# A change to a kernel

A Trainium2 kernel in raw Bass. Each change is traced through the code before it is run; then its result is given, and at the end why.

## The inputs

The reference program's inputs, by name, type and shape:

~~~text
r_dense_x: float32 [2048, 128]
ids: int32 [2048, 26]
tbl_0: float32 [1250, 128]
tbl_1: float32 [125000, 128]
tbl_2: float32 [1000, 128]
tbl_3: float32 [1000, 128]
tbl_4: float32 [12500, 128]
tbl_5: float32 [1250, 128]
tbl_6: float32 [12500, 128]
tbl_7: float32 [12500, 128]
tbl_8: float32 [1250, 128]
tbl_9: float32 [1250, 128]
tbl_10: float32 [12500, 128]
tbl_11: float32 [12500, 128]
tbl_12: float32 [1250, 128]
tbl_13: float32 [12500, 128]
tbl_14: float32 [1000, 128]
tbl_15: float32 [1000, 128]
tbl_16: float32 [12500, 128]
tbl_17: float32 [1000, 128]
tbl_18: float32 [12500, 128]
tbl_19: float32 [1250, 128]
tbl_20: float32 [1250, 128]
tbl_21: float32 [1250, 128]
tbl_22: float32 [1000, 128]
tbl_23: float32 [1000, 128]
tbl_24: float32 [1250, 128]
tbl_25: float32 [1000, 128]
W_top1: float32 [479, 512]
b_top1: float32 [512]
W_top2: float32 [512, 256]
b_top2: float32 [256]
W_top3: float32 [256, 1]
~~~

## The kernel

This version passes the check below.

~~~python
from contextlib import ExitStack
import numpy as np
import concourse.bass as bass
from concourse import mybir
F32 = mybir.dt.float32
F32R = mybir.dt.float32r
I32 = mybir.dt.int32
ALU = mybir.AluOpType
ACT = mybir.ActivationFunctionType
P = 128
D = 128
TABLES = 26
F = TABLES + 1
FPAD = 32
HID1, HID2 = 512, 256
HALF = 2 * P
KEPT = 6
CHUNKS, VROWS = 8, 125
PAIRS = KEPT // 2
GATHERED = TABLES - KEPT
TURN = 4
TURNS = GATHERED // TURN
ROWS_IN = 16 * TURN
Z_COLS = [(1, 8), (9, 6), (15, 6), (21, 6)]
Z_WIDTH = 8
GROUP = 4
BATCH = 8
BATCHES = P // GROUP // BATCH
RECTS = [(0, 2, 3, 5), (0, 5, 3, 8), (1, 0, 3, 11), (1, 3, 3, 14), (2, 0, 3, 18), (2, 3, 3, 20),
         (3, 0, 3, 24), (3, 3, 3, 26), (0, 0, 2, 2)]
RECT_AT = [sum(r[3] for r in RECTS[:n]) for n in range(len(RECTS))]
ZP_ROWS = [P, P, RECT_AT[-1], D]
ZP_CHUNKS = len(ZP_ROWS)
USES = 4 * TURNS + 2 * PAIRS
TURN_USE = [2, 8, 15, 21]
PAIR_USE = [[0, 1, 7], [13, 14, 20]]
MLP_OUTS = HID1 // P + HID2 // P + 1
def turn_use(i, r):
    return TURN_USE[r % 4] + USES * (r // 4)
def pair_use(a, p):
    return PAIR_USE[a % 2][p] + USES * (a // 2)
def bass_dlrm_tower(nc, dense_t, ids_gathered, ids_kept, gathered, kept, w1, b1, w2, b2, w3, out):
    B = ids_gathered.shape[0]
    LOOPS = B // P // 4
    with ExitStack() as ctx:
        def sb(name, shape, dt=F32):
            return ctx.enter_context(nc.sbuf_tensor(name, shape, dt))
        def pb(name, shape):
            return ctx.enter_context(nc.psum_tensor(name, shape, F32))
        def sem(name):
            return ctx.enter_context(nc.semaphore(name))
        ident = sb("ident", [P, P])
        nought, turnstile = sb("nought", [P, 1]), sb("turnstile", [P, 4])
        row_int, row_no = sb("row_int", [P, CHUNKS], I32), sb("row_no", [P, CHUNKS])
        table_hi = sb("table_hi", [VROWS, KEPT, CHUNKS, D], F32R)
        table_lo = sb("table_lo", [VROWS, KEPT, CHUNKS, D], F32R)
        ids_now = sb("ids_now", [P, 4, GATHERED], I32)
        rows = sb("rows", [P, 4, GATHERED, D])
        ids_row = sb("ids_row", [P, 2, KEPT, HALF], I32)
        hot = sb("hot", [P, 2, CHUNKS, HALF], F32R)
        stage = [sb(f"stage{i}", [P, KEPT + 1, HALF]) for i in range(2)]
        feat = [sb(f"feat{i}", [P, P, FPAD]) for i in range(2)]
        z = [sb(f"z{i}", [P, Z_WIDTH, HALF]) for i in range(2)]
        zp = [sb(f"zp{i}", [P, ZP_CHUNKS, HALF]) for i in range(2)]
        w1_sb = sb("w1_sb", [P, ZP_CHUNKS, HID1])
        w2_sb = sb("w2_sb", [P, HID1 // P, HID2])
        w3_sb = sb("w3_sb", [P, HID2 // P])
        b1_sb = sb("b1_sb", [P, HID1 // P])
        b2_sb = sb("b2_sb", [P, HID2 // P])
        hid1 = sb("hid1", [P, HID1 // P, HALF])
        hid2 = sb("hid2", [P, HID2 // P, HALF])
        y = sb("y", [1, HALF])
        ps_feat = [pb(f"ps_feat{i}", [P, 512]) for i in range(2)]
        ps_gram = [pb(f"ps_gram{i}", [P, BATCH, P]) for i in range(2)]
        ps_mlp = [pb(f"ps_mlp{i}", [P, 512]) for i in range(2)]
        constants_set = sem("constants_set")
        ident_ready = sem("ident_ready")
        row_no_ready = sem("row_no_ready")
        pads_ready = sem("pads_ready")
        weights_landed = sem("weights_landed")
        table_landed = [sem(f"table_landed{n}") for n in range(KEPT)]
        hi_ready, lo_ready = sem("hi_ready"), sem("lo_ready")
        ids_landed = [sem(f"ids_landed{r}") for r in range(4)]
        rows_landed = [[sem(f"rows_landed{r}_{n}") for n in range(TURNS)] for r in range(4)]
        passed = sem("passed")
        ids_row_landed = [sem(f"ids_row_landed{a}") for a in range(2)]
        dense_landed = [sem(f"dense_landed{a}") for a in range(2)]
        hot_built = sem("hot_built")
        hot_used = sem("hot_used")
        turned = sem("turned")
        emptied = [sem("emptied0"), sem("emptied1")]
        staged_used = sem("staged_used")
        gram_done = sem("gram_done")
        z_copied = [sem("z_copied0"), sem("z_copied1")]
        packed = [sem("packed0"), sem("packed1")]
        mlp_done = sem("mlp_done")
        mlp_copied = sem("mlp_copied")
        y_written = sem("y_written")
        y_free = sem("y_free")
        block = ctx.enter_context(nc.Block())
        PACK_IN = 16 * (len(RECTS) + 1)
        def lent(n):
            if n < 4:
                return z[n // 2][0:VROWS, 4 * (n % 2):4 * (n % 2 + 1), :].rearrange("p c d -> p (c d)")
            return rows[0:VROWS, 3, CHUNKS * (n - 4):CHUNKS * (n - 3), :].rearrange("p c d -> p (c d)")
        @block.sync
        def _(sp):
            def load_ids(at, r):
                sp.dma_start(ids_now[:, r, :], ids_gathered[bass.ds(at, P), :]).then_inc(ids_landed[r], 16)
            def load_half(at, a):
                sp.dma_start(ids_row[:, a, :, :], ids_kept[:, bass.ds(at, HALF)].partition_broadcast(P)
                             ).then_inc(ids_row_landed[a], 16)
            def load_dense(at, a):
                sp.dma_start(stage[a][:, KEPT, :], dense_t[:, bass.ds(at, HALF)]).then_inc(dense_landed[a], 16)
            def pack(i, a):
                for e in range(2):
                    sp.wait_ge(z_copied[e], BATCHES // 2 * (4 * i + 2 * a + 2))
                for (q, c, width, height), at in zip(RECTS, RECT_AT):
                    sp.dma_start(zp[a][at:at + height, 0:width, :],
                                 z[a][FPAD * q:FPAD * q + height, c:c + width, :]).then_inc(packed[a], 16)
                sp.dma_start(zp[a][:, ZP_CHUNKS - 1, :], dense_t[:, bass.ds((2 * i + a) * HALF, HALF)]
                             ).then_inc(packed[a], 16)
            def load_table(n):
                sp.dma_start(lent(n), kept[n].rearrange("(p c) d -> p (c d)", c=CHUNKS)
                             ).then_inc(table_landed[n], 16)
            load_ids(0, 0)
            for n in range(4):
                load_table(n)
            load_half(0, 0)
            for n in range(4, KEPT):
                load_table(n)
            load_ids(P, 1)
            load_dense(0, 0)
            load_half(HALF, 1)
            load_ids(2 * P, 2)
            load_dense(HALF, 1)
            load_ids(3 * P, 3)
            sp.dma_start(w1_sb[:], w1).then_inc(weights_landed, 16)
            sp.dma_start(w2_sb[:], w2.rearrange("(k p) m -> p k m", p=P)).then_inc(weights_landed, 16)
            sp.dma_start(w3_sb[:], w3).then_inc(weights_landed, 16)
            sp.dma_start(b1_sb[:], b1).then_inc(weights_landed, 16)
            sp.dma_start(b2_sb[:], b2).then_inc(y_free, 16)
            with sp.Fori(0, LOOPS - 1) as i:
                for a in range(2):
                    sp.wait_ge(hot_built, KEPT * (2 * i + a + 1))
                    load_half((2 * i + a + 2) * HALF, a)
                    for r in range(2 * a, 2 * a + 2):
                        for n in range(TURNS):
                            sp.wait_ge(rows_landed[r][n], ROWS_IN * (i + 1))
                        load_ids((4 * i + r + 4) * P, r)
                    sp.wait_ge(staged_used, 2 * (2 * i + a + 1))
                    load_dense((2 * i + a + 2) * HALF, a)
                    pack(i, a)
            pack(LOOPS - 1, 0)
            pack(LOOPS - 1, 1)
        @block.gpsimd
        def _(pool):
            def gather(i, r):
                pool.wait_ge(ids_landed[r], 16 * (i + 1))
                nc.gpsimd.tensor_tensor(turnstile[:, r:r + 1], nought[:], nought[:], ALU.add).then_inc(passed, 1)
                for n in range(TURNS):
                    for f in range(TURN * n, TURN * (n + 1)):
                        nc.gpsimd.indirect_dma_start(
                            rows[:, r, f, :], None, gathered[f],
                            bass.IndirectOffsetOnAxis(ap=ids_now[:, r, f:f + 1], axis=0),
                        ).then_inc(rows_landed[r][n], 16)
            nc.gpsimd.iota(row_int[:], [[1, CHUNKS]], base=0, channel_multiplier=CHUNKS).then_inc(row_no_ready, 1)
            pool.wait_ge(constants_set, 2)
            nc.gpsimd.affine_select(out=ident[:], in_=ident[:], compare_op=ALU.not_equal, fill=1.0, base=0,
                                    pattern=[[-1, P]], channel_multiplier=1).then_inc(ident_ready, 1)
            for r in range(4):
                if r == 3:
                    pool.wait_ge(hi_ready, KEPT)
                    pool.wait_ge(lo_ready, KEPT)
                gather(0, r)
            with pool.Fori(1, LOOPS) as i:
                for r in range(4):
                    pool.wait_ge(turned, TURNS * (4 * i + r - 3))
                    pool.wait_ge(passed, 4 * i + r)
                    gather(i, r)
        def emptied_before(use, i, bank):
            return USES // 2 * i + (use - bank + 1) // 2
        @block.tensor
        def _(pe):
            def bank_free(use, i):
                if use >= 2 or not isinstance(i, int) or i > 0:
                    pe.wait_ge(emptied[use % 2], emptied_before(use, i, use % 2))
            def turn(i, r):
                for n in range(TURNS):
                    use = turn_use(i, r) + n
                    pe.wait_ge(rows_landed[r % 4][n], ROWS_IN * (i + r // 4 + 1))
                    bank_free(use, i)
                    for k in range(TURN):
                        mm = nc.tensor.transpose(ps_feat[use % 2][:, k * P:(k + 1) * P],
                                                 rows[:, r % 4, TURN * n + k, :], ident[:])
                    mm.then_inc(turned, 1)
            def look_up(i, a, p):
                use = pair_use(a, p)
                bank_free(use, i)
                for k in range(2):
                    pe.wait_ge(hot_built, KEPT * (2 * i + a) + 2 * p + k + 1)
                    for c in range(CHUNKS):
                        for table in (table_hi, table_lo):
                            mm = nc.tensor.matmul(ps_feat[use % 2][:, k * HALF:(k + 1) * HALF],
                                                  table[:, 2 * p + k, c, :], hot[0:VROWS, k, c, :],
                                                  start=(c == 0 and table is table_hi),
                                                  stop=(c == CHUNKS - 1 and table is table_lo))
                    mm.then_inc(hot_used, 1)
            def products(i, r, ms):
                if ms[0] == 0:
                    for e in range(2):
                        pe.wait_ge(emptied[e], emptied_before(turn_use(i, r) + TURNS, i, e))
                    pe.wait_ge(staged_used, 4 * i + r + 1)
                x = feat[r % 2]
                for m in ms:
                    b = BATCHES * r + m
                    if b >= 2 or not isinstance(i, int) or i > 0:
                        pe.wait_ge(z_copied[b % 2], BATCHES * 2 * i + b // 2)
                    for c in range(BATCH):
                        s = GROUP * (BATCH * m + c)
                        mm = nc.tensor.matmul(
                            ps_gram[b % 2][:, c, 0:GROUP * F],
                            x[:, s:s + GROUP, :].rearrange("d s f -> d (s f)"),
                            x[:, s:s + GROUP, 0:F], start=True, stop=True)
                    mm.then_inc(gram_done, 1)
            def layer1(i, a, ns):
                u = MLP_OUTS * (a % 2)
                if ns[0] == 0:
                    pe.wait_ge(packed[a % 2], PACK_IN * (i + a // 2 + 1))
                for n in ns:
                    if n >= 1:
                        pe.wait_ge(mlp_copied, MLP_OUTS * (2 * i + a) + n - 1)
                    for c, height in enumerate(ZP_ROWS):
                        mm = nc.tensor.matmul(ps_mlp[(u + n) % 2][:, 0:HALF], w1_sb[0:height, c, n * P:(n + 1) * P],
                                              zp[a % 2][0:height, c, :], start=(c == 0), stop=(c == ZP_CHUNKS - 1))
                    mm.then_inc(mlp_done, 1)
            def layer2(i, a):
                u = MLP_OUTS * (a % 2) + HID1 // P
                pe.wait_ge(mlp_copied, MLP_OUTS * (2 * i + a) + HID1 // P)
                for n in range(HID2 // P):
                    for c in range(HID1 // P):
                        mm = nc.tensor.matmul(ps_mlp[(u + n) % 2][:, 0:HALF], w2_sb[:, c, n * P:(n + 1) * P],
                                              hid1[:, c, :], start=(c == 0), stop=(c == HID1 // P - 1))
                    mm.then_inc(mlp_done, 1)
            def layer3(i, a):
                u = MLP_OUTS * (a % 2) + MLP_OUTS - 1
                pe.wait_ge(mlp_copied, MLP_OUTS * (2 * i + a) + MLP_OUTS - 1)
                for c in range(HID2 // P):
                    mm = nc.tensor.matmul(ps_mlp[u % 2][0:1, 0:HALF], w3_sb[:, c:c + 1], hid2[:, c, :],
                                          start=(c == 0), stop=(c == HID2 // P - 1))
                mm.then_inc(mlp_done, 1)
            def half(i, a, before, after):
                turn(i, 2 * a + 1)
                products(i, 2 * a, [0, 1])
                if after:
                    look_up(i, a + 1, 0)
                products(i, 2 * a, [2, 3])
                if before:
                    layer1(i, a - 1, [0, 1])
                if after:
                    look_up(i, a + 1, 1)
                    turn(i, 2 * a + 2)
                if before:
                    layer1(i, a - 1, [2, 3])
                products(i, 2 * a + 1, [0, 1])
                if after:
                    look_up(i, a + 1, 2)
                if before:
                    layer2(i, a - 1)
                products(i, 2 * a + 1, [2, 3])
                if before:
                    layer3(i, a - 1)
            pe.wait_ge(ident_ready, 1)
            pe.wait_ge(hi_ready, KEPT)
            pe.wait_ge(lo_ready, KEPT)
            look_up(0, 0, 0)
            look_up(0, 0, 1)
            turn(0, 0)
            look_up(0, 0, 2)
            half(0, 0, False, True)
            pe.wait_ge(weights_landed, 16 * 4)
            with pe.Fori(0, LOOPS - 1) as i:
                half(i, 1, True, True)
                half(i, 2, True, True)
            last = LOOPS - 1
            half(last, 1, True, False)
            layer1(last, 1, [0, 1, 2, 3])
            layer2(last, 1)
            layer3(last, 1)
        def copy_products(eng, copy, ms, i, r):
            for m in ms:
                b = BATCHES * r + m
                eng.wait_ge(gram_done, BATCHES * 4 * i + b + 1)
                s = P * (r % 2) + GROUP * BATCH * m
                for j in range(GROUP):
                    for q, (g, width) in enumerate(Z_COLS):
                        at = F * j + g
                        last = copy(
                            z[r // 2 % 2][FPAD * q:FPAD * (q + 1), 0:width, s + j:s + GROUP * BATCH:GROUP],
                            ps_gram[b % 2][FPAD * j:FPAD * (j + 1), :, at:at + width].rearrange("p b c -> p c b"))
                last.then_inc(z_copied[b % 2], 1)
        @block.scalar
        def _(act):
            copy = nc.scalar.copy
            def stage_pair(i, a, p):
                use = pair_use(a, p)
                act.wait_ge(hot_used, KEPT * (2 * i + a) + 2 * p + 2)
                if a >= 2:
                    act.wait_ge(staged_used, 2 * (2 * i + a - 1))
                copy(stage[a % 2][:, 2 * p:2 * p + 2, :], ps_feat[use % 2][:].rearrange("d (f s) -> d f s", f=2)
                     ).then_inc(emptied[use % 2], 1)
            def copy_turned(i, r):
                for n in range(TURNS):
                    use = turn_use(i, r) + n
                    act.wait_ge(turned, TURNS * (4 * i + r) + n + 1)
                    copy(feat[r % 2][:, :, TURN * n:TURN * (n + 1)].rearrange("d s f -> d f s"),
                         ps_feat[use % 2][:].rearrange("d (f s) -> d f s", f=TURN)).then_inc(emptied[use % 2], 1)
            def results(i, a, layer, ns):
                hid, bias, first = [(hid1, b1_sb, 0), (hid2, b2_sb, HID1 // P)][layer - 1]
                for n in ns:
                    act.wait_ge(mlp_done, MLP_OUTS * (2 * i + a) + first + n + 1)
                    nc.scalar.activation(hid[:, n, :], ps_mlp[(MLP_OUTS * (a % 2) + first + n) % 2][:, 0:HALF],
                                         ACT.Relu, bias=bias[:, n:n + 1]).then_inc(mlp_copied, 1)
            def store_y(i, a):
                act.wait_ge(mlp_done, MLP_OUTS * (2 * i + a + 1))
                act.wait_ge(y_free, 16 * (2 * i + a + 1))
                copy(y[:], ps_mlp[(MLP_OUTS * (a % 2) + MLP_OUTS - 1) % 2][0:1, 0:HALF]).then_inc(mlp_copied, 1)
                act.wait_ge(mlp_copied, MLP_OUTS * (2 * i + a + 1))
                act.dma_start(out[bass.ds((2 * i + a) * HALF, HALF), :].rearrange("b o -> o b"), y[:]
                              ).then_inc(y_free, 16)
            def half(i, a, before, after):
                copy_turned(i, 2 * a + 1)
                copy_products(act, copy, [0], i, 2 * a)
                if after:
                    stage_pair(i, a + 1, 0)
                copy_products(act, copy, [2], i, 2 * a)
                if before:
                    results(i, a - 1, 1, [0, 1])
                if after:
                    stage_pair(i, a + 1, 1)
                    copy_turned(i, 2 * a + 2)
                if before:
                    results(i, a - 1, 1, [2, 3])
                copy_products(act, copy, [0], i, 2 * a + 1)
                if after:
                    stage_pair(i, a + 1, 2)
                if before:
                    results(i, a - 1, 2, [0, 1])
                copy_products(act, copy, [2], i, 2 * a + 1)
                if before:
                    store_y(i, a - 1)
            for n in range(KEPT):
                act.wait_ge(table_landed[n], 16)
                copy(table_hi[:, n, :, :].rearrange("p c d -> p (c d)"), lent(n)).then_inc(hi_ready, 1)
            act.wait_ge(lo_ready, KEPT)
            act.wait_ge(pads_ready, 2)
            stage_pair(0, 0, 0)
            stage_pair(0, 0, 1)
            copy_turned(0, 0)
            stage_pair(0, 0, 2)
            half(0, 0, False, True)
            act.wait_ge(weights_landed, 16 * 4)
            with act.Fori(0, LOOPS - 1) as i:
                half(i, 1, True, True)
                half(i, 2, True, True)
            last = LOOPS - 1
            half(last, 1, True, False)
            results(last, 1, 1, [0, 1, 2, 3])
            results(last, 1, 2, [0, 1])
            store_y(last, 1)
            act.wait_ge(y_free, 16 * (2 * LOOPS + 1))
        @block.vector
        def _(dve):
            copy = nc.vector.tensor_copy
            def build_pair(i, a, p):
                if p == 0:
                    dve.wait_ge(ids_row_landed[a % 2], 16 * (i + a // 2 + 1))
                for k in range(2):
                    if a > 0 or p > 0:
                        dve.wait_ge(hot_used, KEPT * (2 * i + a) + 2 * (p - 1) + k + 1)
                    for c in range(CHUNKS):
                        op = nc.vector.tensor_scalar(hot[0:VROWS, k, c, :], ids_row[0:VROWS, a % 2, 2 * p + k, :],
                                                     row_no[0:VROWS, c:c + 1], None, ALU.is_equal)
                    op.then_inc(hot_built, 1)
            def take_staged(i, r):
                h = r // 2
                for e in range(2):
                    dve.wait_ge(emptied[e], emptied_before(pair_use(h, PAIRS - 1) + 1, i, e))
                dve.wait_ge(dense_landed[h % 2], 16 * (i + h // 2 + 1))
                copy(feat[r % 2][:, :, GATHERED:F].rearrange("d s f -> d f s"),
                     stage[h % 2][:, :, P * (r % 2):P * (r % 2) + P]).then_inc(staged_used, 1)
            def half(i, a, after):
                take_staged(i, 2 * a + 1)
                if after:
                    build_pair(i, a + 1, 0)
                copy_products(dve, copy, [1], i, 2 * a)
                if after:
                    build_pair(i, a + 1, 1)
                copy_products(dve, copy, [3], i, 2 * a)
                if after:
                    build_pair(i, a + 1, 2)
                copy_products(dve, copy, [1], i, 2 * a + 1)
                if after:
                    take_staged(i, 2 * a + 2)
                copy_products(dve, copy, [3], i, 2 * a + 1)
            nc.vector.memset(ident[:], 0.0).then_inc(constants_set, 1)
            nc.vector.memset(nought[:], 0.0).then_inc(constants_set, 1)
            for x in feat:
                nc.vector.memset(x[:, :, F:FPAD], 0.0).then_inc(pads_ready, 1)
            dve.wait_ge(row_no_ready, 1)
            copy(row_no[:], row_int[:]).then_inc(row_no_ready, 1)
            for n in range(KEPT):
                dve.wait_ge(hi_ready, n + 1)
                nc.vector.tensor_tensor(table_lo[:, n, :, :].rearrange("p c d -> p (c d)"), lent(n),
                                        table_hi[:, n, :, :].rearrange("p c d -> p (c d)").bitcast(F32),
                                        ALU.subtract).then_inc(lo_ready, 1)
            dve.wait_ge(row_no_ready, 2)
            build_pair(0, 0, 0)
            build_pair(0, 0, 1)
            build_pair(0, 0, 2)
            take_staged(0, 0)
            half(0, 0, True)
            with dve.Fori(0, LOOPS - 1) as i:
                half(i, 1, True)
                half(i, 2, True)
            half(LOOPS - 1, 1, False)
def lay_out_w1(w1, order):
    w = np.zeros((P, ZP_CHUNKS, w1.shape[1]), w1.dtype)
    i, j = np.triu_indices(F, k=1)
    row = np.full((F, F), -1)
    row[i, j] = row[j, i] = np.arange(len(i))
    for (q, first, width, height), at in zip(RECTS, RECT_AT):
        for c in range(width):
            g = Z_COLS[q][0] + first + c
            n = min(g, height)
            w[at:at + n, c] = w1[row[order[:n], order[g]]]
    w[:, ZP_CHUNKS - 1] = w1[len(i):]
    return w
def kernel(**inputs):
    import concourse.bacc as bacc
    from concourse.bass_utils import run_bass_kernel_spmd
    x = {k: np.asarray(v) for k, v in inputs.items()}
    tables = [x[f"tbl_{f}"] for f in range(TABLES)]
    kept = [f for f in range(TABLES) if len(tables[f]) == CHUNKS * VROWS][:KEPT]
    gathered = [f for f in range(TABLES) if f not in kept]
    order = np.array(gathered + kept + [TABLES])
    arrays = {"in_dense_t": np.ascontiguousarray(x["r_dense_x"].T)}
    arrays["in_ids_gathered"] = np.ascontiguousarray(x["ids"][:, gathered])
    arrays["in_ids_kept"] = np.ascontiguousarray(x["ids"][:, kept].T)
    for f in range(TABLES):
        arrays[f"in_tbl_{f}"] = tables[f]
    arrays["in_w1"] = lay_out_w1(x["W_top1"], order)
    arrays["in_b1"] = np.ascontiguousarray(x["b_top1"].reshape(-1, P).T)
    arrays["in_w2"] = x["W_top2"]
    arrays["in_b2"] = np.ascontiguousarray(x["b_top2"].reshape(-1, P).T)
    arrays["in_w3"] = np.ascontiguousarray(x["W_top3"].reshape(-1, P).T)
    nc = bacc.Bacc("TRN2", target_bir_lowering=False, num_devices=1)
    aps = {k: nc.dram_tensor(k, a.shape, mybir.dt.from_np(a.dtype), kind="ExternalInput").ap()
           for k, a in arrays.items()}
    out = nc.dram_tensor("out_y", (x["ids"].shape[0], 1), F32, kind="ExternalOutput").ap()
    bass_dlrm_tower(nc, aps["in_dense_t"], aps["in_ids_gathered"], aps["in_ids_kept"],
                    [aps[f"in_tbl_{f}"] for f in gathered], [aps[f"in_tbl_{f}"] for f in kept],
                    aps["in_w1"], aps["in_b1"], aps["in_w2"], aps["in_b2"], aps["in_w3"], out)
    r = run_bass_kernel_spmd(nc, [arrays], core_ids=[0])
    return r.results[0]["out_y"]
~~~

## The check

Each version is built for the chip and then run in the instruction-level simulator with its race detector on. The run must end, and the outputs must be finite and agree with the reference within bounds. A version can fail by a data race, a semaphore race, a deadlock, NaN or inf, wrong values, a read of memory that it has not written, or a refusal by the build. The simulator fills memory that was never written with NaN and refuses most reads of bytes that still belong to an earlier tile. The race detector takes semaphore waits and drains, with what follows from them, as order. Queue order serves between TensorE's matmuls and transposes, except in the row-tile case below; on another engine it does not order a compute instruction's write after an earlier compute instruction's read, whatever the distance. It also counts as data races, when nothing orders them, two engines on one PSUM bank and 32-partition quadrant, reads included; two matmuls from different row tiles of one tiling mode into one bank and quadrant; and two Pool instructions in which different Q7 cores both read or both write the same 16 partitions, the cores being counted from each operand's start partition. A wait on an engine's compute instruction covers its earlier compute instructions. Most reads of SBUF or PSUM bytes last written under another tensor's name are refused, padding included.

## Change 1, to the kernel above

~~~diff
--- before.py
+++ after.py
@@ -32,13 +32,13 @@
 ZP_ROWS = [P, P, RECT_AT[-1], D]
 ZP_CHUNKS = len(ZP_ROWS)
 USES = 4 * TURNS + 2 * PAIRS
-TURN_USE = [2, 8, 15, 21]
-PAIR_USE = [[0, 1, 7], [13, 14, 20]]
+TURN_USE = [3, 9, 16, 22]
+PAIR_USE = [[-5, 1, 2], [8, 14, 15]]
 MLP_OUTS = HID1 // P + HID2 // P + 1
 def turn_use(i, r):
     return TURN_USE[r % 4] + USES * (r // 4)
 def pair_use(a, p):
-    return PAIR_USE[a % 2][p] + USES * (a // 2)
+    return 0 if (a, p) == (0, 0) else PAIR_USE[a % 2][p] + USES * (a // 2)
 def bass_dlrm_tower(nc, dense_t, ids_gathered, ids_kept, gathered, kept, w1, b1, w2, b2, w3, out):
     B = ids_gathered.shape[0]
     LOOPS = B // P // 4
@@ -250,32 +250,30 @@
                                           start=(c == 0), stop=(c == HID2 // P - 1))
                 mm.then_inc(mlp_done, 1)
             def half(i, a, before, after):
+                turn(i, 2 * a)
+                if after:
+                    look_up(i, a + 1, 0)
+                products(i, 2 * a, [0, 1])
+                if before:
+                    layer1(i, a - 1, [0, 1])
+                products(i, 2 * a, [2, 3])
+                if before:
+                    layer1(i, a - 1, [2, 3])
                 turn(i, 2 * a + 1)
-                products(i, 2 * a, [0, 1])
-                if after:
-                    look_up(i, a + 1, 0)
-                products(i, 2 * a, [2, 3])
-                if before:
-                    layer1(i, a - 1, [0, 1])
                 if after:
                     look_up(i, a + 1, 1)
-                    turn(i, 2 * a + 2)
-                if before:
-                    layer1(i, a - 1, [2, 3])
                 products(i, 2 * a + 1, [0, 1])
                 if after:
                     look_up(i, a + 1, 2)
+                products(i, 2 * a + 1, [2, 3])
                 if before:
                     layer2(i, a - 1)
-                products(i, 2 * a + 1, [2, 3])
-                if before:
                     layer3(i, a - 1)
             pe.wait_ge(ident_ready, 1)
             pe.wait_ge(hi_ready, KEPT)
             pe.wait_ge(lo_ready, KEPT)
             look_up(0, 0, 0)
             look_up(0, 0, 1)
-            turn(0, 0)
             look_up(0, 0, 2)
             half(0, 0, False, True)
             pe.wait_ge(weights_landed, 16 * 4)
@@ -329,25 +327,24 @@
                 act.dma_start(out[bass.ds((2 * i + a) * HALF, HALF), :].rearrange("b o -> o b"), y[:]
                               ).then_inc(y_free, 16)
             def half(i, a, before, after):
+                copy_turned(i, 2 * a)
+                if after:
+                    stage_pair(i, a + 1, 0)
+                copy_products(act, copy, [0], i, 2 * a)
+                if before:
+                    results(i, a - 1, 1, [0, 1])
+                copy_products(act, copy, [2], i, 2 * a)
+                if before:
+                    results(i, a - 1, 1, [2, 3])
                 copy_turned(i, 2 * a + 1)
-                copy_products(act, copy, [0], i, 2 * a)
-                if after:
-                    stage_pair(i, a + 1, 0)
-                copy_products(act, copy, [2], i, 2 * a)
-                if before:
-                    results(i, a - 1, 1, [0, 1])
                 if after:
                     stage_pair(i, a + 1, 1)
-                    copy_turned(i, 2 * a + 2)
-                if before:
-                    results(i, a - 1, 1, [2, 3])
                 copy_products(act, copy, [0], i, 2 * a + 1)
                 if after:
                     stage_pair(i, a + 1, 2)
+                copy_products(act, copy, [2], i, 2 * a + 1)
                 if before:
                     results(i, a - 1, 2, [0, 1])
-                copy_products(act, copy, [2], i, 2 * a + 1)
-                if before:
                     store_y(i, a - 1)
             for n in range(KEPT):
                 act.wait_ge(table_landed[n], 16)
@@ -356,7 +353,6 @@
             act.wait_ge(pads_ready, 2)
             stage_pair(0, 0, 0)
             stage_pair(0, 0, 1)
-            copy_turned(0, 0)
             stage_pair(0, 0, 2)
             half(0, 0, False, True)
             act.wait_ge(weights_landed, 16 * 4)
@@ -390,18 +386,17 @@
                 copy(feat[r % 2][:, :, GATHERED:F].rearrange("d s f -> d f s"),
                      stage[h % 2][:, :, P * (r % 2):P * (r % 2) + P]).then_inc(staged_used, 1)
             def half(i, a, after):
-                take_staged(i, 2 * a + 1)
                 if after:
                     build_pair(i, a + 1, 0)
+                take_staged(i, 2 * a)
                 copy_products(dve, copy, [1], i, 2 * a)
                 if after:
                     build_pair(i, a + 1, 1)
                 copy_products(dve, copy, [3], i, 2 * a)
+                take_staged(i, 2 * a + 1)
+                copy_products(dve, copy, [1], i, 2 * a + 1)
                 if after:
                     build_pair(i, a + 1, 2)
-                copy_products(dve, copy, [1], i, 2 * a + 1)
-                if after:
-                    take_staged(i, 2 * a + 2)
                 copy_products(dve, copy, [3], i, 2 * a + 1)
             nc.vector.memset(ident[:], 0.0).then_inc(constants_set, 1)
             nc.vector.memset(nought[:], 0.0).then_inc(constants_set, 1)
@@ -418,7 +413,6 @@
             build_pair(0, 0, 0)
             build_pair(0, 0, 1)
             build_pair(0, 0, 2)
-            take_staged(0, 0)
             half(0, 0, True)
             with dve.Fori(0, LOOPS - 1) as i:
                 half(i, 1, True)
~~~

### Trace

1. Hunks in order.
- Constants: `TURN_USE`, `PAIR_USE` and `pair_use` renumber uses of the two `ps_feat` banks, and so change `emptied` wait values.
- PE `half`: `turn(i, 2 * a)` moves from the previous half into this one. `look_up(a+1, 0)` goes before the first products, layer1 comes earlier or later between products, and layer2 and layer3 sit together at the end.
- PE prologue: `turn(0, 0)` is removed (now inside `half(0, 0)`).
- ACT `half` and prologue: the same reordering for `copy_turned`, `stage_pair`, `results` and `store_y`.
- DVE `half` and prologue: `take_staged(i, 2a)` moves into its own half, `take_staged(2a+1)` after `copy_products [3]` of 2a, and `build_pair(a+1, 2)` after `[1]` of 2a+1.
No shape, buffer or semaphore is new.

2. Do the use numbers match PE issue order? TURNS = 5, USES = 26. The prologue look_ups get 0, 1, 2. Half 0: turn 0 gets 3..7, look_up(1,0) gets 8, turn 1 gets 9..13, then 14 and 15. Half 1: turn 2 gets 16..20, look_up(2,0) gets -5+26 = 21, turn 3 gets 22..26, then 27 and 28. Half 2: turn 4 gets 3+26 = 29..33, look_up(3,0) gets 34, turn 5 gets 35..39, then 40 and 41. The next trip starts at 16+26 = 42. The sequence has no hole, and the last half ends with turn 3 at 22..26 plus the offset. The -5 is never used raw: a = 0, p = 0 returns 0, and loop calls have a+1 of 2 or 3.

3. Does ACT empty in the same order? ACT does three `stage_pair`, then `copy_turned(2a)`, `stage_pair(a+1,0)`, `copy_turned(2a+1)`, and pairs 1 and 2. That is identical. `emptied_before(use, i, bank)` counts earlier uses of that parity: use 2 gives emptied[0] >= 1, use 3 gives emptied[1] >= 1, use 8 gives emptied[0] >= 4 (0, 2, 4, 6). USES is even, so parity survives each trip. PE never writes a `ps_feat` bank that ACT still reads.

4. Are the features complete before products? For r = 0 the wait is at use 8, emptied 4 and 4, covering 0..7 (turn 0 being 3..7). For r = 1 it is use 14: 7 and 7. `staged_used >= 4 * i + r + 1` covers the DVE columns. `take_staged` for h = 0 waits for use 3: emptied[0] >= 2, emptied[1] >= 1, exactly the three pairs. For h = 1, use 16 gives 8 and 8; for h = 2, use 29 gives 15 and 14.

5. Can a `feat` write overtake an older matmul read? Four writers moved.
- `take_staged(2a)` writes feat[0], last read by products(2a-2). DVE has done `copy_products [3]` of 2a-2 in the previous half, which waits on `gram_done` for that final batch.
- `take_staged(2a+1)` writes feat[1], read by products(2a-1); `[3]` of 2a-1 ended the previous half.
- `copy_turned(2a)` follows ACT's `[2]` of 2a-1, later than all of 2a-2.
- `copy_turned(2a+1)` follows ACT's `[0]` of 2a, whose gram wait is past batch 3 of 2a-1.
Matmuls complete in program order as the Trainium skill's TensorE page states, so these counts are enough.

6. `stage`: `stage_pair(a+1, 0)` now comes before the products of half a. It overwrites stage[(a+1)%2], read by the takes of half a-1. Its wait is `staged_used >= 2 * (2 * i + (a+1) - 1)`, that is 2 for a+1 = 2 at i = 0, both takes of half 0. Half 1's buffer is new at its first use. Dense loads wait for both takes of half h before loading h+2, so neither the bytes nor `dense_landed` are passed early.

7. `hot`: `build_pair` for pair p, slot k waits for the use of the same slot by the previous pair. For a = 1, p = 0 the values are 5 and 6, served by the prologue's third look_up. In half a, pair 1 is built after `[1]` of 2a and needs look_up(a+1,0), which PE issues before products(2a). Pair 2 is built after `[1]` of 2a+1, and PE issues those products before look_up 2. SP reloads ids_row only after `hot_built` reaches 6(h+1), all the builds of h.

8. Does a cycle appear between PE, ACT and DVE? Middle half a:
- DVE builds pair 0, then takes 2a; PE does turn, look_up 0, products [0,1]; ACT turns, stages pair 0, copies [0].
- Batch 2 needs ACT's copy of batch 0, and batch 3 needs DVE's copy of 1. DVE builds pair 1 in between copy 1 and copy 3, needing only look_up 0.
- turn(2a+1) and ACT's copies match. `take_staged(2a+1)` needs staging of half a, already old. products(2a+1) batch 1 needs copy 3 of 2a, before that take on DVE.
- look_up 2 needs pair 2, built after copy 1. ACT stages pair 2 after copy 0. Batches 2 and 3 follow.
No edge points backwards.

9. MLP banks. For half h, output g = 7h+n uses bank g%2. layer1 n = 0 has no wait; its bank was last held by 7h-2, which layer3(h-1) covered with `mlp_copied >= 7h-1`. n = 1 waits 7h, the previous y copy; n = 2 waits 7h+1; n = 3 waits 7h+2. ACT runs results [0,1] after copy [0] and before copy [2], and PE puts layer1 [0,1] before products [2,3]. layer2 waits 7h+4, and layer3 waits 7h+6. ACT's layer 2 results follow copy [2] of 2a+1, whose products PE now issues before layer2. The pair closes without a cycle.
hid1 is rewritten only after `mlp_done >= 7h+1`, past the earlier layer2; hid2 likewise.

10. `z` and `zp`. The z buffer of half h is read by pack(h-2). PE's layer1(h-2) takes the full `packed` wait in half h-1, before products(2h), and both copiers wait on `gram_done`. pack(h) writes zp after `z_copied` for all of half h, so after layer1(h-2). The same chain keeps pack(h) from raising `packed` before the h-2 wait has passed.

11. Can SP starve the new order? layer1(h-1) needs pack(h-1), which SP reaches after the builds, row landings, takes and copies of half h-1. None needs half h's layer1. The ids for half h+1 come in step h-1, which passes pack(h-2) first: old work. Dense data for h+1 needs only the takes of h-1. For Pool, `turned` still rises in the order 0, 1, 2, and each gather waits for the turn four earlier.

12. `b2_sb` is loaded with `y_free`, while layer 2 results read it with no direct wait on that. Does the move weaken this? SP issues pack(0) after b2, and PE waits for `packed` before layer1, then raises `mlp_done` for ACT. The Trainium skill says completion is not FIFO per issuing engine, so on the chip this is no strict guarantee. The chain in front of the read is the same waits before and after the change, and layer 2 now comes later in its half. The detector's view of it is not altered. The first full wait, `y_free >= 16`, is still in `store_y` after that read.

13. Last half: `after` False drops the look_ups, staging and builds on all three engines, while turns 2 and 3, both takes and all copies remain. The counts of `turned`, `staged_used` and `z_copied` end complete, and layer1..3 follow as before. Operand shapes are unchanged, so the build has nothing new to refuse.

14. Weighing: the riskiest new accesses are the earlier `stage_pair(a+1, 0)` and the moved `take_staged(2a)`. The first is closed by `act.wait_ge(staged_used, 2 * (2 * i + a - 1))`, the second by DVE's prior `gram_done` wait in `copy_products [3]`. Use numbering, banks and cross-engine order all close. The remaining doubt is b2, which the change leaves on the same chain. A pass is expected.

Verdict before the run: it passes the check (chance of passing: 93 in 100).

### Result

The version deadlocked.

~~~text
DeadlockException: Deadlock detected!
simulate(): machine quiescent with 37 timeline(s) still parked — deadlock:
  core 0 I-1906: parked on SemWait { wait: SyncWait { sync_type: semaphore, id: 146, ant_name: Some("emptied1"), wait_mode: sem_ge_imm, wait_value: Some(50), wait_reg: None }, receive_overhead_ns: 29 }
  core 0 I-223: parked on SemWait { wait: SyncWait { sync_type: semaphore, id: 149, ant_name: Some("z_copied0"), wait_mode: sem_ge_imm, wait_value: Some(32), wait_reg: None }, receive_overhead_ns: 0 }
  core 0 I-2564: parked on SemWait { wait: SyncWait { sync_type: semaphore, id: 144, ant_name: Some("turned"), wait_mode: sem_ge_imm, wait_value: Some(77), wait_reg: None }, receive_overhead_ns: 8 }
[cut]
~~~

## Trying a fix

`emptied1` at 50 is PE's `bank_free(23, 3)`: 13 * 3 + 11, in the second group of turn 3 of the last half. `z_copied0` at 32 is SP's `pack(3, 1)`, and `turned` at 77 is ACT's second copy of that turn; both only wait behind PE. The rest is cut. The changed `half` issues use 21, `look_up(i, a + 1, 0)`, before turn 3, and `TURN_USE` therefore starts turn 3 at 22. With `after` False use 21 never runs, so bank 1 has been emptied only 49 times. The wait of `products` for turn 3 would be one short too. A repair must close the hole for both engines and all counts. `turn_use` serves them all, and r = 3 meets an integer `i` only in the last half.

~~~diff
--- before.py
+++ after.py
@@ -37,5 +37,5 @@
 MLP_OUTS = HID1 // P + HID2 // P + 1
 def turn_use(i, r):
-    return TURN_USE[r % 4] + USES * (r // 4)
+    return TURN_USE[r % 4] + USES * (r // 4) - (1 if r == 3 and isinstance(i, int) else 0)
 def pair_use(a, p):
     return 0 if (a, p) == (0, 0) else PAIR_USE[a % 2][p] + USES * (a // 2)
~~~

In the last half turn 3 now takes uses 21 to 25, right after turn 2's 16 to 20. Its second group waits for `emptied[0]` at 50, and its products wait for 52 on both banks, which the copies supply. PE and ACT swap banks together. Loop trips keep their numbers, since their `i` is no integer. The remaining risk is a race that the deadlock hid; the waits around `feat`, `stage` and the MLP banks recount cleanly. Chance of passing: 93 in 100.

The patched version passed the check.

The pass confirms that the missing use 21 stalled the run and that no second fault that the check can see stood behind it. The check was a simulation; the patched version was not run on a chip. It cures the fault: the wait counts now match the uses issued, and the order set by the change is kept whole. Nothing is given up. The layer 2 read of `b2_sb` still has no wait of its own on `y_free` and rests on the `packed` wait, as before the change.

## Why change 1 failed

The rule comes from the code: `emptied_before` derives its count from a use's number, so every lower number of the same bank has to have been issued before it. Before the change the skippable `look_up` took use 26, behind turn 3's 21 to 25, and skipping it left no hole. The Trainium skill's page on hangs lists unsatisfiable semaphore waits as a cause, so a chip would hang too (not run).

The trace in hindsight. Step 2 went wrong. It listed "look_up(2,0) gets -5+26 = 21", then closed with "The sequence has no hole, and the last half ends with turn 3 at 22..26 plus the offset". It issued every use only for halves in which `after` is True, and carried turn 3's numbers over to the last half without asking who issues use 21 there.

Step 13 held the missing fact: "`after` False drops the look_ups, staging and builds". It then checked `turned`, `staged_used` and `z_copied`, and left out `emptied`, which the dropped `stage_pair` feeds and turn 3 still waits on. Its statements that the counts "end complete" and that "layer1..3 follow as before" are therefore false, since `turned` stops at 76, and so is step 14's "Use numbering, banks and cross-engine order all close". Evaluating `bank_free` for turn 3 in `half(last, 1, True, False)` would have shown it. Step 3's claim that `emptied_before` counts earlier uses holds only while every number is used.

Step 8 tested middle halves only, so its finding of no cycle did not reach this case. The chain of step 12 to the `b2_sb` read is unchanged in the patched version, but its doubt about the chip went too far. Each DMA engine's increment lands only after that engine's earlier writes. The last load of `pack`, on the same queue and over 128 partitions, uses all 16 engines, as the load of `b2_sb` does, so the full `packed` wait covers it.

To carry over. When a reordering puts a conditionally issued use of a shared bank ahead of an unconditional one, recount the fixed use numbers and the semaphore waits built on them for the trip in which the condition is False.
